# A change to a kernel

A Trainium2 kernel in raw Bass. Each change is traced through the code before it is run; then its result is given, and at the end why.

## The inputs

From the reference program:

~~~python
kernel_name = 'mk_decoder_postln_d1_seqx_r8_951b7f'
~~~

The reference program's inputs, by name, type and shape:

~~~text
x: float32 [32, 64, 256]
ctx_512: float32 [32, 64, 64]
L0_attn_Wq: float32 [256, 256]
L0_attn_Wk: float32 [256, 256]
L0_attn_Wv: float32 [256, 256]
L0_attn_Wg: float32 [256, 256]
L0_attn_Wp: float32 [256, 256]
L0_xattn_Wq: float32 [2048, 256]
L0_xattn_w_kc_q: float32 [16, 128, 192]
L0_xattn_w_kc_kv: float32 [16, 128, 64]
L0_xattn_W_qr: float32 [16, 192, 64]
L0_xattn_W_kr: float32 [16, 64, 64]
L0_xattn_Wo: float32 [256, 2048]
L0_ffn_gate_weight: float32 [32, 256]
L0_ffn_gate_up_proj: float32 [32, 192, 256]
L0_ffn_down_proj: float32 [32, 256, 96]
L0_ffn_layer_alpha: float32 []
~~~

## The kernel

This version passes the check below. Parts that the changes do not touch are left out, as marked.

~~~python
from contextlib import ExitStack
import numpy as np
import concourse.bass as bass
from concourse import mybir
F32 = mybir.dt.float32
F32R = mybir.dt.float32r
I32 = mybir.dt.int32
ALU = mybir.AluOpType
ACT = mybir.ActivationFunctionType
AX = mybir.AxisListType.X
P = 128
D = 256
KC = D // P
SEQ = 64
TOKENS = 32 * SEQ
TILES = 4
BT = TILES * P
BLOCKS = TOKENS // BT
SEQS = BT // SEQ
PAIRS = 8
DC = 64
DQ = 192
HALF = DQ // 2
EXPERTS = 32
INTER = 96
TOPK = 8
TAU = 0.05
GROUP = 4
ROWS = GROUP * INTER // P
SHARE = INTER // ROWS
GROUPS = EXPERTS // GROUP
GW = GROUP * INTER
LN_EPS = 1e-5
RMS_EPS = float(np.finfo(np.float32).eps)
RSQRT_SEED = 1597463007.0
def build(nc, a, out, c_dram):
    ctx = ExitStack()
    sb = lambda stack, name, shape, dt=F32: stack.enter_context(nc.sbuf_tensor(name, shape, dt))
    sem = lambda name: ctx.enter_context(nc.semaphore(name))
# ... lines 40 to 57 left out
    qkgv = sb(att, "qkgv", [P, PAIRS, BT])
    lq = sb(att, "lq", [P, PAIRS, BT])
    u_w = sb(att, "u_w", [P, PAIRS, D])
    roped = sb(att, "roped", [P, 2, 4, BT])
    kv = sb(att, "kv", [P, SEQS, DC])
    kt = sb(att, "kt", [P, SEQS, DC])
    bd = sb(att, "bd", [P, SEQS, P])
    bdT = sb(att, "bdT", [P, SEQS, P])
    prod = sb(att, "prod", [P, 4, BT])
    x1 = sb(att, "x1", [P, TILES, D])
# ... lines 68 to 87 left out
    at = flat[:, 0:2048].rearrange("p (k r s) -> p k r s", k=2, s=P)
    ct = flat[:, 2048:3072].rearrange("p (r s) -> p r s", s=P)
    raw_wq = lq[:, :, :].rearrange("p r n -> p (r n)").rearrange("p (h c) -> p h c", h=16)
    raw_kcq = flat[:, 0:3072].rearrange("p (h q) -> p h q", h=16)
    x2f = x2T_all[:, :, :].rearrange("p c n -> p (c n)")
    l_qr = x2f[:, 0:2048].rearrange("p (r k n) -> p r k n", r=PAIRS, k=4)
    r_kr = x2f[:, 2048:2560].rearrange("p (r n) -> p r n", r=PAIRS)
    raw_wo = x2f.rearrange("p (h n) -> p h n", h=16)
    raw_kv = prod[:, 0:2, :].rearrange("p a n -> p (a n)").rearrange("p (h d) -> p h d", h=16)
    raw_w = [w.rearrange("p (c n) -> p c n", n=D)
             for w in (prod[:, 2, :], prod[:, 3, :], roped[:, 1, 2, :], roped[:, 1, 3, :])]
# ... lines 99 to 120 left out
    GU = KC * 2 * GW
    def gate_up(w, kc, gu, j):
        o = (kc * 2 + gu) * GW + j * P
        return w[:, o:o + P]
    def down(w, j, m):
        o = GU + j * D + m * P
        return w[:, o:o + P]
    ps = ctx.enter_context(nc.psum_tensor("ps", [P, 8, 512], F32))
    bank = lambda i: ps[:, i, :]
    KV_BANKS = (3, 5)
    LOGITS = ps[:, 5, 0:TILES * EXPERTS]
    m_bank = lambda g, h: 4 + (g + h) % 2
    q_bank = lambda p, h: (6 if p < PAIRS - 1 else 2, 7)[h]
    LAST_LOGITS = ps[:, 4, 0:TILES * EXPERTS]
    s_ident, s_tables = sem("ident_loaded"), sem("tables_loaded")
# ... lines 136 to 158 left out
    s_q, s_rp, s_rope = sem("q_big_in_psum"), sem("rope_products_ready"), sem("roped_ready")
    s_qr, s_lq = sem("latent_q_in_psum"), sem("latent_q_ready")
    s_sc, s_sub, s_exp, s_nrm = sem("xscores_in_psum"), sem("shifted_ready"), sem("exp_ready"), sem("weights_ready")
    s_tp, s_at = sem("weightsT_in_psum"), sem("weightsT_ready")
    s_av, s_ct = sem("latent_ctx_in_psum"), sem("latent_ctx_ready")
# ... lines 164 to 181 left out
    class Own:
        def __init__(self, eng, s):
            self.eng, self.s, self.n = eng, s, 0
        def step(self, ins):
            ins.then_inc(self.s, 1)
            self.n += 1
            return self.n
        def need(self, n=None):
            self.eng.wait_ge(self.s, self.n if n is None else n)
        def restart(self):
            self.need()
            self.eng.sem_clear(self.s)
            self.n = 0
    def split_matmuls(pe, dst, l_hi, l_lo, r_hi, r_lo, first, last, check=False):
        pe.matmul(dst, l_hi, r_hi, start=first, stop=False, skip_group_check=check)
        pe.matmul(dst, l_hi, r_lo, start=False, stop=False, skip_group_check=check)
        return pe.matmul(dst, l_lo, r_hi, start=False, stop=last, skip_group_check=check)
    def rsqrt(dve, own, value, y, t, half=None):
        own.need()
        own.step(dve.tensor_scalar(y.bitcast(I32), value.bitcast(I32), -0.5, RSQRT_SEED, ALU.mult, ALU.add))
        for _ in range(3):
            own.need()
            if half is not None:
                own.step(dve.scalar_tensor_tensor(out=t, in0=y, scalar=half, in1=y, op0=ALU.mult, op1=ALU.mult))
            else:
                own.step(dve.tensor_tensor(t, y, y, ALU.mult))
                own.need()
# ... lines 209 to 211 left out
    STEPS = 2 * BLOCKS * ROWS
    NB = 2 * BLOCKS
    def place(k):
        return k // (BLOCKS * ROWS) % 2, k // ROWS % BLOCKS, k % ROWS
    cols = lambda n: slice(n * BT, (n + 1) * BT)
    def over_groups(eng, body):
        body(0, True, False)
        with eng.Fori(0, GROUPS // 2 - 2) as i:
            body(i + 1, False, False)
        body(GROUPS // 2 - 1, False, True)
    C_BANKS = (6, 7, 5, 4)
    def turn_c(pe, n):
        if n == LAST:
            pe.wait_ge(s_c, BLOCKS)
        else:
            pe.wait_ge(s_kept, 32 * LAST + 1)
        for t in range(TILES):
            src = rt[:, 3, t, :] if n == LAST else c_all[:, TILES * n + t, :]
            mm = pe.transpose(ps[0:EXPERTS, C_BANKS[n], t * P:(t + 1) * P], src, ident[:])
        mm.then_inc(s_ctp, 1)
    def cT_out(act, n):
        act.wait_ge(s_q, 24 * BLOCKS)
        act.wait_ge(s_ctp, n + 1)
        act.activation(cT[0:EXPERTS, cols(n)], ps[0:EXPERTS, C_BANKS[n], :], ACT.Copy).then_inc(s_cT, 1)
    def y_hi_out(act, n):
        src = x2T[:] if n == LAST else x2T_all[:, :, cols(n)]
        if n == LAST:
            act.wait_ge(s_x2T, 4 * BLOCKS)
        else:
            act.wait_ge(s_q, 24 * BLOCKS)
            act.wait_ge(s_kept, 32 * LAST + 1)
        act.activation(y_hi[:, :, cols(n)], src, ACT.Copy).then_inc(s_yhi, 1)
    def y_lo_out(pool, n):
        src = x2T[:] if n == LAST else x2T_all[:, :, cols(n)]
        pool.wait_ge(s_yhi, n + 1)
        pool.tensor_tensor(y_lo[:, :, cols(n)], src, y_hi[:, :, cols(n)].bitcast(F32), ALU.subtract).then_inc(s_ylo, 1)
    def f_hi_out(act, w, part):
        s = slice(part * 768, (part + 1) * 768)
        act.activation(f_hi[:, w, s], f_raw[:, w, s], ACT.Copy).then_inc(s_fhi, 1)
    def f_lo_out(pool, w, g):
        pool.wait_ge(s_fhi, g * 3 + 3)
        pool.tensor_tensor(f_lo[:, w], f_raw[:, w], f_hi[:, w].bitcast(F32), ALU.subtract).then_inc(s_flo, 1)
    F_PARTS = 6
    F_LO_STEPS = (5, 15)
    def f_lo_part(dve, w, g, part):
        dve.wait_ge(s_fhi, g * 3 + part // 2 + 1)
        s = slice(part * 384, (part + 1) * 384)
        ins = dve.tensor_tensor(f_lo[:, w, s], f_raw[:, w, s], f_hi[:, w, s].bitcast(F32), ALU.subtract)
        if part == F_PARTS - 1:
            ins.then_inc(s_flo, 1)
    def h_lo_out(eng, done, k, used=True):
        eng.wait_ge(s_hhi, done + 1)
        if used:
            eng.wait_ge(s_d, done - 2)
        if eng is nc.gpsimd and k == POOL_STEP:
            eng.wait_ge(s_hlo, done)
        eng.tensor_tensor(h_lo[:, k % 3], hc[:, k % 2], h_hi[:, k % 3].bitcast(F32), ALU.subtract).then_inc(s_hlo, 1)
    TURN_C = 7
    X2_STEP, LOGITS_STEP, ROUTE_STEPS = 0, 1, (1, 2, 3, 4, 5, 6)
    FINAL_BANKS = (4, 4, 0, 2)
    POOL_STEP = 17
    FINAL_STEP = 18
    def final_sum(n):
        f = FINAL_BANKS[n]
        return ps[:, f:f + 2, :].rearrange("p k (t d) -> p (k t) d", d=D)
    def ffn_scalar(act, x2T_out):
        def body(it, first, last):
            base = it * STEPS
            def hi(k):
                act.wait_ge(s_hc, base + k + 1)
                if not first or k >= 3:
                    act.wait_ge(s_d, base + k - 2)
                act.activation(h_hi[:, k % 3], hc[:, k % 2], ACT.Copy).then_inc(s_hhi, 1)
            for k in range(STEPS):
                act.wait_ge(s_g, base + k + 1)
# ... lines 287 to 317 left out
        def final_apply(n):
            y = final_sum(n)
            act.wait_ge(s_scale, n + 1)
            for t in range(2 if n == LAST else TILES):
                act.activation(res[:, n, t], y[:, t], ACT.Identity, bias=fscale[:, n, 1, t:t + 1],
                               scale=fscale[:, n, 0, t:t + 1]).then_inc(s_res, 1)
        over_groups(act, body)
    def ffn_pool(pool):
        y_lo_out(pool, LAST)
        for k in range(POOL_STEP, STEPS):
            h_lo_out(pool, (GROUPS // 2 - 1) * STEPS + k, k)
    def ffn_sync(sp, keep_x2):
        def load(w, g):
            sp.dma_start(f_raw[:, w, 0:GU], a["L0_ffn_gate_up_proj"][g]).then_inc(s_fload[w], 16)
            sp.dma_start(f_raw[:, w, GU:], a["L0_ffn_down_proj"][g]).then_inc(s_fload[w], 16)
        def load_c(w, g, n):
            rows = c_dram[g, :, cols(n)].unsqueeze(1).broadcast_to((GROUP, SHARE, BT))
            sp.dma_start(cb[:, w, cols(n)], rows).then_inc(s_cb[w][n], 16)
        def store_c(n):
            sp.wait_ge(s_cT, n + 1)
            sp.dma_start(c_dram.rearrange("g e t -> (g e) t")[:, cols(n)], cT[0:EXPERTS, cols(n)]).then_inc(s_cdram, 16)
            sp.wait_ge(s_cdram, 16 * n + 16)
            load_c(0, 0, n)
            load_c(1, 1, n)
# ... lines 342 to 364 left out
    def ffn_vector(dve, own, shift_logits, route):
        dve.sem_inc(s_acc, 1)
        def final_norm(n, part):
            y = final_sum(n)
            own.need()
            if part == 0:
                dve.wait_ge(s_ft, n + 1)
                for t in range(TILES):
                    own.step(dve.bn_stats(fst[:, t, :], y[:, t]))
            else:
                for t in range(TILES):
                    own.step(dve.bn_aggr(fmv[:, t, :], fst[:, t, :]))
# ... lines 377 to 383 left out
        def body(it, first, last):
            base = it * STEPS
            def lo(k):
                h_lo_out(dve, base + k, k, not first or k >= 3)
            def accumulate(nb):
                n = nb % BLOCKS
                if first and nb == LAST:
                    dve.wait_ge(s_kept, 32 * LAST + 17)
                dve.wait_ge(s_d, base + ROWS * (nb + 1))
                dve.wait_ge(s_acc, it * NB + nb + 1)
                dve.tensor_tensor(acc[:, :, cols(n)], acc[:, :, cols(n)], ps[:, 6:8, :], ALU.add).then_inc(s_acc, 1)
            for k in range(STEPS):
                if (k - 5) % ROWS == 0 and (not first or k >= 5):
# ... lines 397 to 433 left out
    def ffn_tensor(pe, turn_x2, logits):
        def body(it, first, last):
            base = it * STEPS
            def up(k):
# ... lines 438 to 444 left out
                if first and k == 0:
                    pe.wait_ge(s_sub, 8 * BLOCKS)
                if first and k == 1:
                    pe.wait_ge(s_at, 4 * BLOCKS)
# ... lines 449 to 455 left out
            def dn(k):
                w, n, j = place(k)
                pe.wait_ge(s_hlo, base + k + 1)
                if first and k == 0:
                    pe.wait_ge(s_r2, 4 * BLOCKS)
                    pe.wait_ge(s_x2T, 4 * BLOCKS)
                if j == 0:
                    pe.wait_ge(s_acc, it * NB + k // ROWS + 1)
                for m in range(KC):
                    mm = split_matmuls(pe, bank(6 + m), down(f_hi[:, w], j, m), down(f_lo[:, w], j, m),
                                       h_hi[:, k % 3], h_lo[:, k % 3], j == 0, j == ROWS - 1)
                mm.then_inc(s_d, 1)
            def turn_out(n):
# ... lines 469 to 474 left out
                for t in range(TILES):
                    for m in range(KC):
                        c = n * BT + t * P
                        mm = pe.transpose(ps[:, f + t // 2, (t % 2) * D + m * P:(t % 2) * D + (m + 1) * P],
                                          acc[:, m, c:c + P], ident[:])
                mm.then_inc(s_ft, 1)
# ... lines 481 to 504 left out
    LAST = BLOCKS - 1
    def over_blocks(eng, linear, pairs, cross):
        linear(0)
        pairs(0, False, True)
        with eng.Fori(0, LAST - 1) as b:
            cross(b, True)
            pairs(b + 1, True, True)
        cross(LAST - 1, True)
        pairs(LAST, True, False)
        cross(LAST, False)
    @block.sync
    def _(sp):
        def load_x(b):
            sp.dma_start(xb[:], a["x"][b]).then_inc(s_xb, 16)
        def load_kv(b):
            for h in range(2):
                sp.dma_start(kv[64 * h:64 * h + 64, :, :], a["ctx_512"][b]).then_inc(s_kv, 16)
# ... lines 522 to 532 left out
        sp.wait_ge(s_wlo, 4)
        sp.dma_start(raw_kv, a["L0_xattn_w_kc_kv"]).then_inc(s_raw3, 16)
        for dst, name in ((ropeq[:], "ropeq"), (rev_index[:], "rev_index"), (gate_w[:], "L0_ffn_gate_weight")):
            sp.dma_start(dst, a[name]).then_inc(s_tables, 16)
        sp.dma_start(alpha[:], a["L0_ffn_layer_alpha"].broadcast_to((P, 1))).then_inc(s_tables, 16)
        sp.wait_ge(s_mps, PAIRS // 2)
        sp.dma_start(raw_wo, a["L0_xattn_Wo"]).then_inc(s_raw3, 16)
        def keep_x2(b):
            sp.wait_ge(s_x2T, 4 * b + 4)
            sp.dma_start(x2T_all[:, :, bass.ts(b, BT)], x2T[:]).then_inc(s_kept, 16)
        def keep_c(b):
            sp.wait_ge(s_c, b + 1)
            sp.dma_start(c_all[:, bass.ts(b, TILES), :], rt[:, 3, :, :]).then_inc(s_kept, 16)
        def next_kv(b):
            sp.wait_ge(s_bd, 2 * b + 2)
            load_kv(b + 1)
        def next_x(b):
            sp.wait_ge(s_r1, 2 * b + 2)
            load_x(b + 1)
# ... lines 552 to 562 left out
    def _(pool):
# ... lines 564 to 567 left out
        def rope_kv(b):
            pool.wait_ge(s_kv, 32 * b + 32)
            for lo, src in ((0, 32), (32, 0)):
                sink = ropek[:, 1, lo:lo + 32].unsqueeze(1).broadcast_to((P, SEQS, 32))
                pool.tensor_tensor(kt[:, :, lo:lo + 32], kv[:, :, src:src + 32], sink, ALU.mult).then_inc(s_kprod, 1)
            pool.wait_ge(s_kprod, 3 * b + 2)
            pool.tensor_tensor(kv[:], kv[:], cosk, ALU.mult).then_inc(s_kprod, 1)
        def diagonal(b):
            pool.wait_ge(s_kprod, 3 * b + 3)
            for h in range(2):
                r = slice(64 * h, 64 * h + 64)
                if h:
                    pool.wait_ge(s_bd, 2 * b + 1)
                pool.tensor_tensor(bd[r, :, 64 * h:64 * h + 64], kv[r], kt[r], ALU.add).then_inc(s_bd, 1)
            pool.wait_ge(s_bd, 2 * b + 2)
        def linear(b):
            rope_kv(b)
            diagonal(b)
        def pairs(b, later, following):
            if later:
                pool.wait_ge(s_uo, 4 * b)
            for p in range(PAIRS):
                for k in range(2):
                    pool.wait_ge(s_rp, 24 * b + 3 * p + k + 1)
                    if p >= 2 and k == 0:
                        pool.wait_ge(s_qr, 8 * b + p - 1)
                    pool.tensor_tensor(roped[:, p % 2, k], prod[:, 2 * k], prod[:, 2 * k + 1], ALU.add)\
                        .then_inc(s_rope, 1)
        def cross(b, following):
            if following:
                rope_kv(b + 1)
                pool.wait_ge(s_seqfree, b + 1)
                diagonal(b + 1)
            else:
                for n in range(LAST):
                    y_lo_out(pool, n)
                    if n == 0:
                        f_lo_out(pool, 0, 0)
        over_blocks(pool, linear, pairs, cross)
        ffn_pool(pool)
    @block.scalar
    def _(act):
        def squares(b):
            act.wait_ge(s_xb, 16 * b + 16)
            for t in range(TILES):
                act.activation(xn[:, t], xb[:, t], ACT.Square, accum_out=ss[:, t:t + 1]).then_inc(s_ss, 1)
        def xT_hi_out(b, m, s_in, s_done):
            act.wait_ge(s_in, 2 * b + m + 1)
            act.activation(xT_hi[:, m], bank((6, 7)[m]), ACT.Copy).then_inc(s_done, 1)
        def tanh(b, i):
            act.wait_ge(s_pj, 8 * b + i + 1)
            act.activation(qkgv[:, (0, 1, 2, 3, 6, 7, 4, 5)[i]], bank(6 + i % 2), ACT.Tanh, scale=0.5).then_inc(s_th, 1)
        def x2T_out(b, t, f):
            act.wait_ge(s_x2t, 4 * b + t + 1)
            if t == 0:
                act.wait_ge(s_kept, 32 * b + 1)
            act.activation(x2T[:, :, t * P:(t + 1) * P],
                           ps[:, f, 0:KC * P].rearrange("p (c s) -> p c s", c=KC), ACT.Copy).then_inc(s_x2T, 1)
        def bdT_out(b, i):
            act.wait_ge(s_bdt, 2 * b + i + 1)
            act.activation(bdT[:, 4 * i:4 * i + 4, :].rearrange("p s n -> p (s n)"), bank(KV_BANKS[i]), ACT.Copy)\
                .then_inc(s_bdT, 1)
        def a_hi_out(k):
            p, kc = k // KC, k % KC
            act.wait_ge(s_aps, k + 1)
            act.activation(a_hi[:, kc, p, :], ps[:, k % 4, 0:384], ACT.Copy).then_inc(s_ahi, 1)
        def linear(b):
            squares(b)
            def w_hi_out(i):
                act.wait_ge(s_raw0[i], 16)
                act.activation(w_hi[:, i], raw_w[i], ACT.Copy).then_inc(s_whi, 1)
            w_hi_out(0)
            xT_hi_out(b, 0, s_xt, s_xthi)
            xT_hi_out(b, 1, s_xt, s_xthi)
            for i in range(1, 4):
                w_hi_out(i)
            tanh(b, 0)
            tanh(b, 1)
            for g in range(PAIRS // 2):
                act.wait_ge(s_mps, g + 1)
                for h in range(2):
                    act.activation(m_w[64 * h:64 * h + 64, 2 * g:2 * g + 2, :],
                                   ps[64 * h:64 * h + 64, m_bank(g, h), :].rearrange("p (r n) -> p r n", r=2),
                                   ACT.Copy).then_inc(s_m, 1)
            for i in range(2, 6):
                tanh(b, i)
            for k in range(4):
                a_hi_out(k)
            tanh(b, 6)
            tanh(b, 7)
            for k in range(4, 16):
                a_hi_out(k)
            for i in range(PAIRS // 2):
                act.wait_ge(s_ups, i + 1)
                act.activation(u_w[:, 2 * i:2 * i + 2, :], bank(4 + i % 2).rearrange("p (r d) -> p r d", d=D), ACT.Copy)\
                    .then_inc(s_u, 1)
            xT_hi_out(b, 0, s_x1t, s_x1hi)
            xT_hi_out(b, 1, s_x1t, s_x1hi)
            bdT_out(b, 0)
            bdT_out(b, 1)
        def pairs(b, later, following):
            act.wait_ge(s_x1, 4 * b + 4)
            if later:
                x2T_out(b - 1, 2, 5)
            else:
                act.activation(x1[:], xn[:], ACT.Copy).then_inc(s_x1c, 1)
            for p in range(PAIRS):
                act.wait_ge(s_qr, 8 * b + p + 1)
                for h in range(2):
                    for th in range(2):
                        r = 64 * (h ^ th)
                        ins = act.activation(lq[64 * h:64 * h + 64, p, 256 * th:256 * th + 256],
                                             ps[r:r + 64, q_bank(p, h), 0:256], ACT.Copy)
                ins.then_inc(s_lq, 1)
                if later and p == 0:
                    x2T_out(b - 1, 3, 2)
                    act.activation(x1[:], xn[:], ACT.Copy).then_inc(s_x1c, 1)
                if later and p == 2:
                    act.wait_ge(s_lsub, b)
                    act.activation(rt[:, 1], rt[:, 0], ACT.Exp).then_inc(s_lexp, 1)
                if following and p == 1:
                    act.wait_ge(s_x1c, b + 1)
                    squares(b + 1)
        def cross(b, following):
            n = b + 1
            def expo(t):
                for i in range(2):
                    w = e[:, t % 2, i * 512:(i + 1) * 512]
                    act.wait_ge(s_sub, 8 * b + 2 * t + i + 1)
                    act.activation(w, w, ACT.Exp).then_inc(s_exp, 1)
            def turned(t):
                act.wait_ge(s_tp, 4 * b + t + 1)
                act.activation(at[:, t % 2], ps[:, 2:4, :].rearrange("p k (r s) -> p (k r) s", s=P), ACT.Copy)\
                    .then_inc(s_at, 1)
            def context(t):
                for h in range(2):
                    act.wait_ge(s_av, 8 * b + 2 * t + h + 1)
                    act.activation(ct[:, :, 64 * h:64 * h + 64], bank(4 + h).rearrange("p (r s) -> p r s", s=SEQ),
                                   ACT.Copy).then_inc(s_ct, 1)
            xout = lambda t: x2T_out(b, t, 5 if following else 7)
            if following:
                xT_hi_out(n, 0, s_xt, s_xthi)
                xT_hi_out(n, 1, s_xt, s_xthi)
                expo(0)
                tanh(n, 0)
                tanh(n, 1)
                turned(0)
                expo(1)
                tanh(n, 2)
                context(0)
                tanh(n, 3)
                expo(2)
                tanh(n, 4)
                turned(1)
                tanh(n, 5)
                context(1)
                tanh(n, 6)
                expo(3)
                tanh(n, 7)
                turned(2)
                context(2)
                xout(0)
                turned(3)
                xout(1)
                context(3)
                xT_hi_out(n, 0, s_x1t, s_x1hi)
                xT_hi_out(n, 1, s_x1t, s_x1hi)
                bdT_out(n, 0)
                bdT_out(n, 1)
            else:
                for m in range(LAST):
                    cT_out(act, m)
                expo(0)
                turned(0)
                expo(1)
                context(0)
                y_hi_out(act, 0)
                expo(2)
                turned(1)
                context(1)
                act.wait_ge(s_fload[0], 32)
                f_hi_out(act, 0, 0)
                turned(2)
                expo(3)
                context(2)
                f_hi_out(act, 0, 1)
                turned(3)
                f_hi_out(act, 0, 2)
                xout(0)
                context(3)
                xout(1)
                y_hi_out(act, 1)
                y_hi_out(act, 2)
        over_blocks(act, linear, pairs, cross)
        ffn_scalar(act, x2T_out)
    @block.vector
    def _(dve):
        own = Own(dve, s_own_v)
        bc = lambda x, n: x.unsqueeze(2).broadcast_to((P, x.shape[1], n))
        def norm_rows(src, t0, n, s_done):
            for t in range(t0, t0 + n):
                own.step(dve.bn_stats(stats[:, t, :], src[:, t]))
            own.need()
            for t in range(t0, t0 + n):
                own.step(dve.bn_aggr(mv[:, t, :], stats[:, t, :]))
            own.need()
            val, y, w = (nt[:, k, t0:t0 + n] for k in range(3))
            own.step(dve.tensor_scalar(val, mv[:, t0:t0 + n, 1], LN_EPS, None, ALU.add))
            if n == 1:
                own.step(dve.tensor_scalar(half, mv[:, t0:t0 + n, 1], LN_EPS, -0.5, ALU.add, ALU.mult))
            rsqrt(dve, own, val, y, w, half if n == 1 else None)
            own.need()
            for t in range(t0, t0 + n):
                dve.tensor_scalar(src[:, t], src[:, t], mv[:, t, 0:1], nt[:, 1, t:t + 1], ALU.subtract, ALU.mult)\
                    .then_inc(s_done, 1)
        def rms(b):
            dve.wait_ge(s_ss, 4 * b + 4)
            own.need()
            own.step(dve.tensor_scalar(nt[:, 0], ss, 1.0 / D, RMS_EPS, ALU.mult, ALU.add))
            rsqrt(dve, own, nt[:, 0], nt[:, 1], nt[:, 2])
            own.need()
            for t in range(TILES):
                dve.tensor_scalar(xn[:, t], xb[:, t], nt[:, 1, t:t + 1], None, ALU.mult).then_inc(s_xn, 1)
        def xT_lo_out(b, m, s_in, s_done):
            dve.wait_ge(s_in, 2 * b + m + 1)
            dve.tensor_tensor(xT_lo[:, m], bank(6 + m), xT_hi[:, m].bitcast(F32), ALU.subtract).then_inc(s_done, 1)
        def silu(b, i):
            dve.wait_ge(s_th, 8 * b + i + 1)
            dst = qkgv[:, (0, 1, 2, 3, 6, 7)[i]]
            dve.scalar_tensor_tensor(out=dst, in0=dst, scalar=1.0, in1=bank(6 + i % 2), op0=ALU.add, op1=ALU.mult)\
                .then_inc(s_pa, 1)
        def masked(b):
            dve.wait_ge(s_st, b + 1)
            dve.tensor_tensor(st[:].rearrange("p (t n) -> p t n", n=P), bank(6).rearrange("p (t n) -> p t n", n=P),
                              mask[:].unsqueeze(1).broadcast_to((P, TILES, P)), ALU.mult).then_inc(s_sm, 1)
        def gated(b, m):
            dve.wait_ge(s_ot, 2 * b + m + 1)
            dve.scalar_tensor_tensor(out=gT[:, m], in0=gT[:, m], scalar=1.0, in1=bank((7, 6)[m]),
                                     op0=ALU.add, op1=ALU.mult).then_inc(s_og, 1)
        def residual1(b, i):
            dve.wait_ge(s_y, 2 * b + i + 1)
            dve.scalar_tensor_tensor(
                out=xn[:, 2 * i:2 * i + 2], in0=bank(7 - i).rearrange("p (t n) -> p t n", n=D), scalar=1.0 / 16,
                in1=xb[:, 2 * i:2 * i + 2], op0=ALU.mult, op1=ALU.add).then_inc(s_r1, 1)
        def norm1(b):
            dve.wait_ge(s_r1, 2 * b + 2)
            own.need()
            norm_rows(xn, 0, TILES, s_x1)
        def a_lo_out(k):
            p, kc = k // KC, k % KC
            dve.wait_ge(s_ahi, k + 1)
            dve.tensor_tensor(a_lo[:, kc, p, :], ps[:, k % 4, 0:384], a_hi[:, kc, p, :].bitcast(F32), ALU.subtract)\
                .then_inc(s_alo, 1)
        def linear(b):
            rms(b)
            def w_lo_out(i):
                dve.wait_ge(s_whi, i + 1)
                dve.tensor_tensor(w_lo[:, i], raw_w[i], w_hi[:, i].bitcast(F32), ALU.subtract).then_inc(s_wlo, 1)
# ... lines 826 to 851 left out
        def times(dst, src, table):
            return dve.tensor_tensor(
                t64(dst), t64(bank(src)), ropeq[:, table, :].unsqueeze(1).broadcast_to((P, SEQS, SEQ)), ALU.mult)
        def pairs(b, later, following):
            own.need()
            for p in range(PAIRS):
# ... lines 858 to 860 left out
                for k in range(3):
                    if k < 2:
# ... lines 863 to 866 left out
                        times(prod[:, 2 * k + 1], f + 1 - k, 2 * k + 1).then_inc(s_rp, 1)
                    else:
                        if p >= 2:
                            dve.wait_ge(s_qr, 8 * b + p - 1)
# ... lines 871 to 882 left out
        def shift(b, t):
# ... lines 884 to 887 left out
            for i in range(2):
                dve.wait_ge(s_sc, 8 * b + 2 * t + i + 1)
                sc = heads(bank(i))
                m = mx[:, t % 2, 8 * i:8 * i + 8]
# ... lines 892 to 894 left out
                dve.tensor_tensor(heads(e[:, t % 2, i * 512:(i + 1) * 512]), sc, bc(m, SEQ), ALU.subtract)\
                    .then_inc(s_sub, 1)
        def normalise(b, t, halves=(0, 1)):
            for i in halves:
                dve.wait_ge(s_exp, 8 * b + 2 * t + i + 1)
                w = heads(e[:, t % 2, i * 512:(i + 1) * 512])
                own.need()
                own.step(dve.tensor_reduce(sm[:, 0, 8 * i:8 * i + 8], w, AX, ALU.add))
                own.need()
                own.step(dve.reciprocal(sm[:, 1, 8 * i:8 * i + 8], sm[:, 0, 8 * i:8 * i + 8]))
                own.need()
                dve.tensor_tensor(w, w, bc(sm[:, 1, 8 * i:8 * i + 8], SEQ), ALU.mult).then_inc(s_nrm, 1)
        def residual2(b, t, f):
            dve.wait_ge(s_uo, 4 * b + t + 1)
            if t == 0:
                dve.wait_ge(s_x1c, b + 1)
            dve.tensor_tensor(x1[:, t], ps[:, f, 0:D], x1[:, t], ALU.add).then_inc(s_r2, 1)
        def norm2(b, t):
            dve.wait_ge(s_r2, 4 * b + t + 1)
            own.need()
            norm_rows(x1, t, 1, s_x2)
        r0, r1, r2, r3 = (rt[:, k] for k in range(4))
        row = lambda k: rs[:, k, :]
        rb = lambda k: bc(row(k), EXPERTS)
        def tt(o, x, y, op):
            own.need()
            own.step(dve.tensor_tensor(o, x, y, op))
        def red(o, x, op):
            own.need()
            own.step(dve.tensor_reduce(o, x, AX, op))
        def shift_logits(b, place):
            lg = place.rearrange("p (t x) -> p t x", x=EXPERTS)
            dve.wait_ge(s_lg, b + 1)
            red(row(0), lg, ALU.max)
            own.need()
            dve.tensor_tensor(r0, lg, rb(0), ALU.subtract).then_inc(s_lsub, 1)
        def route(b, part):
# ... lines 932 to 967 left out
            elif part == 4:
# ... lines 969 to 973 left out
                tt(r2, r2, r1, ALU.add)
            else:
                red(row(0), r2, ALU.add)
                own.need()
# ... lines 978 to 983 left out
        def cross(b, following):
            n = b + 1
            if following:
# ... lines 987 to 1017 left out
                norm2(b, 2)
            else:
                shift(b, 0)
                normalise(b, 0)
                shift(b, 1)
                normalise(b, 1)
                shift(b, 2)
                residual2(b, 0, 6)
                normalise(b, 2)
                shift(b, 3)
                residual2(b, 1, 6)
                normalise(b, 3)
                norm2(b, 0)
                norm2(b, 1)
                residual2(b, 2, 6)
                norm2(b, 2)
                residual2(b, 3, 6)
                norm2(b, 3)
        over_blocks(dve, linear, pairs, cross)
        ffn_vector(dve, own, shift_logits, route)
    @block.tensor
    def _(pe):
        def turn_x(b, m, s_in, s_done):
            for t in range(TILES):
                pe.wait_ge(s_in, 4 * b + t + 1)
                mm = pe.transpose(ps[:, 6 + m, t * P:(t + 1) * P], xn[:, t, m * P:(m + 1) * P], ident[:])
            mm.then_inc(s_done, 1)
        def projection(b, i):
            w, m = (0, 1, 2, 3)[i // 2], i % 2
            if i == 0:
                pe.wait_ge(s_xtlo, 2 * b + 2)
            if i >= 2:
                pe.wait_ge(s_pa, 6 * b + i - 1)
            if w == 2:
                for t in (2 * m, 2 * m + 1):
                    s = slice(t * P, (t + 1) * P)
                    for kc in range(KC):
                        mm = split_matmuls(pe, ps[:, 6 + m, (t % 2) * D:(t % 2 + 1) * D], xT_hi[:, kc, s],
                                           xT_lo[:, kc, s], w_hi[:, w, kc, :], w_lo[:, w, kc, :],
                                           kc == 0, kc == KC - 1)
            else:
                s = slice(m * P, (m + 1) * P)
                for kc in range(KC):
                    mm = split_matmuls(pe, bank(6 + m), w_hi[:, w, kc, s], w_lo[:, w, kc, s], xT_hi[:, kc, :],
                                       xT_lo[:, kc, :], kc == 0, kc == KC - 1)
            mm.then_inc(s_pj, 1)
        def self_scores(b):
            pe.wait_ge(s_th, 8 * b + 7)
            for t in range(TILES):
                s = slice(t * P, (t + 1) * P)
                for kc in range(KC):
                    mm = pe.matmul(ps[:, 6, s], kT[:, kc, s], qT[:, kc, s], start=kc == 0, stop=kc == KC - 1)
            mm.then_inc(s_st, 1)
        def self_context(b, m):
            if m == 0:
                pe.wait_ge(s_th, 8 * b + 8)
                pe.wait_ge(s_pa, 6 * b + 6)
                pe.wait_ge(s_sm, b + 1)
            for t in range(TILES):
                s = slice(t * P, (t + 1) * P)
                mm = pe.matmul(ps[:, 7 - m, s], v[:, t, m * P:(m + 1) * P], st[:, s], start=True, stop=True)
            mm.then_inc(s_ot, 1)
        def attn_out(b, i):
            pe.wait_ge(s_og, 2 * b + 2)
            for t in (2 * i, 2 * i + 1):
                for kc in range(KC):
                    mm = pe.matmul(ps[:, 7 - i, (t % 2) * D:(t % 2 + 1) * D], gT[:, kc, t * P:(t + 1) * P],
                                   wp[:, kc, :], start=kc == 0, stop=kc == KC - 1)
            mm.then_inc(s_y, 1)
        def turn_kv(b, i, f):
            pe.wait_ge(s_bd, 2 * b + 2)
            for q in range(4 * i, 4 * i + 4):
                mm = pe.transpose(ps[:, f, (q % 4) * P:(q % 4 + 1) * P], bd[:, q, :], ident[:])
            mm.then_inc(s_bdt, 1)
        def fold_m():
            pe.wait_ge(s_raw2, 2 * 16)
            for g in range(PAIRS // 2):
                if g >= 2:
                    pe.wait_ge(s_m, 2 * g - 2)
                for p in (2 * g, 2 * g + 1):
                    for k in range(4):
                        for h in range(2):
                            r = slice(64 * h, 64 * h + 64)
                            o = (p % 2 * 4 + k) * DC
                            mm = pe.matmul(ps[r, m_bank(g, h), o:o + DC], l_qr[r, p, k, :], r_kr[r, p, :],
                                           start=True, stop=True)
                mm.then_inc(s_mps, 1)
        def fold_a(k0, k1):
            pe.wait_ge(s_raw1, 32)
            for k in range(k0, k1):
                p, kc = k // KC, k % KC
                if k >= 4:
                    pe.wait_ge(s_alo, k - 3)
                o = ps[:, k % 4, 0:384]
                l = [raw_wq[:, 2 * p + h, kc * P:(kc + 1) * P] for h in range(2)]
                for h in range(2):
                    mm = pe.matmul(o.rearrange("p (k n) -> p k n", k=3)[:, :, 64 * h:64 * h + 64], l[h],
                                   raw_kcq[:, 2 * p + h, :].rearrange("p (k n) -> p k n", k=3),
                                   start=True, stop=True)
                mm.then_inc(s_aps, 1)
        def fold_u():
            pe.wait_ge(s_raw3, 32)
            pe.wait_ge(s_m, PAIRS)
            for i in range(PAIRS // 2):
                if i >= 2:
                    pe.wait_ge(s_u, i - 1)
                for p in (2 * i, 2 * i + 1):
                    for h in range(2):
                        mm = pe.matmul(ps[64 * h:64 * h + 64, 4 + i % 2, (p % 2) * D:(p % 2 + 1) * D],
                                       raw_kv[:, 2 * p + h, :], raw_wo[:, 2 * p + h, :], start=True, stop=True)
                mm.then_inc(s_ups, 1)
        def turn_x2(b, t, f):
            pe.wait_ge(s_x2, 4 * b + t + 1)
            for m in range(KC):
                mm = pe.transpose(ps[:, f, m * P:(m + 1) * P], x1[:, t, m * P:(m + 1) * P], ident[:])
            mm.then_inc(s_x2t, 1)
        def logits(b, place):
            pe.wait_ge(s_x2T, 4 * b + 4)
            for t in range(TILES):
                for kc in range(KC):
                    mm = pe.matmul(place[:, t * EXPERTS:(t + 1) * EXPERTS], x2T[:, kc, t * P:(t + 1) * P],
                                   gate_w[:, kc, :], start=kc == 0, stop=kc == KC - 1)
            mm.then_inc(s_lg, 1)
        def linear(b):
            pe.wait_ge(s_ident, 16)
            turn_x(b, 0, s_xn, s_xt)
            turn_x(b, 1, s_xn, s_xt)
            pe.wait_ge(s_wlo, 1)
            projection(b, 0)
            projection(b, 1)
            fold_m()
            pe.wait_ge(s_wlo, 4)
            for i in range(2, 6):
                projection(b, i)
            fold_a(0, 4)
            projection(b, 6)
            projection(b, 7)
            fold_a(4, 8)
            self_scores(b)
            fold_a(8, 12)
            self_context(b, 0)
            self_context(b, 1)
            fold_a(12, 16)
            pe.wait_ge(s_const, 3 * 16)
            attn_out(b, 0)
            attn_out(b, 1)
            fold_u()
            turn_x(b, 0, s_x1, s_x1t)
            turn_x(b, 1, s_x1, s_x1t)
            pe.wait_ge(s_u, PAIRS // 2)
            pe.wait_ge(s_alo, PAIRS * KC)
            turn_kv(b, 0, KV_BANKS[0])
            turn_kv(b, 1, KV_BANKS[1])
            pe.wait_ge(s_tables, 4 * 16)
            pe.sem_inc(s_kept, 1)
        def pairs(b, later, following):
            def latent_q(p):
                if p == 0:
                    pe.wait_ge(s_bdT, 2 * b + 2)
                if p >= 1:
                    pe.wait_ge(s_lq, 8 * b + p)
                for k in range(4):
                    if k < 2:
                        pe.wait_ge(s_rope, 16 * b + 2 * p + k + 1)
                    elif k == 2:
                        pe.wait_ge(s_rp, 24 * b + 3 * p + 3)
                    if k < 3:
                        pe.nop(nofuse=True)
                    for h in range(2):
                        for th in range(2):
                            i = slice(64 * h, 64 * h + 64)
                            r = 64 * (h ^ th)
                            mm = pe.matmul(ps[r:r + 64, q_bank(p, h), 0:256], m_w[i, p, k * DC:(k + 1) * DC],
                                           roped[i, p % 2, k, 256 * th:256 * th + 256], start=k == 0, stop=k == 3)
                mm.then_inc(s_qr, 1)
            pe.wait_ge(s_x1lo, 2 * b + 2)
            for p in range(PAIRS):
                if p == 1:
                    pe.wait_ge(s_bdT, 2 * b + 2)
                if later and p == 1:
                    turn_x2(b - 1, 2, 5)
                    pe.wait_ge(s_r2, 4 * b)
                    pe.wait_ge(s_ct, 8 * b)
                if p >= 2:
                    pe.wait_ge(s_rp, 24 * b + 3 * p - 3)
                if later and p == 2:
                    turn_x2(b - 1, 3, 2)
                if later and p == 3:
                    logits(b - 1, LOGITS)
                for k in range(3):
                    if later and k == 2 and p in (1, 2):
                        pe.wait_ge(s_x2T, 4 * b - 2 + p)
                    if later and k == 2 and p == 3:
                        pe.wait_ge(s_lsub, b)
                    s = slice(k * P, (k + 1) * P)
                    for kc in range(KC):
                        mm = split_matmuls(pe, bank(3 * (p % 2) + k), a_hi[:, kc, p, s], a_lo[:, kc, p, s],
                                           xT_hi[:, kc, :], xT_lo[:, kc, :], kc == 0, kc == KC - 1)
                    mm.then_inc(s_q, 1)
                if p >= 1:
                    latent_q(p - 1)
            latent_q(PAIRS - 1)
        def cross(b, following):
            n = b + 1
            def scores(t):
                pe.wait_ge(s_rp, 24 * b + 24)
                for p in range(PAIRS):
                    if t >= 1 and p % 4 == 0:
                        pe.wait_ge(s_sub, 8 * b + 2 * t - 1 + p // 4)
                    if t == 0:
                        pe.wait_ge(s_lq, 8 * b + p + 1)
                    for h in range(2):
                        mm = pe.matmul(ps[64 * h:64 * h + 64, p // 4, (p % 4) * P:(p % 4 + 1) * P],
                                       lq[:, p, t * P + 64 * h:t * P + 64 * h + 64], bdT[:, 2 * t + h, :],
                                       start=True, stop=True)
                    if p % 4 == 3:
                        mm.then_inc(s_sc, 1)
            def turn(t):
                for p in range(PAIRS):
                    if p % 4 == 0:
                        pe.wait_ge(s_nrm, 8 * b + 2 * t + p // 4 + 1)
                    mm = pe.transpose(ps[:, 2 + p // 4, (p % 4) * P:(p % 4 + 1) * P], e[:, t % 2, p * P:(p + 1) * P],
                                      ident[:])
                mm.then_inc(s_tp, 1)
            def context(t):
                pe.wait_ge(s_at, 4 * b + t + 1)
                if following and t >= 1:
                    pe.wait_ge(s_r2, 4 * b + t)
                if not following and t == 0:
                    pe.wait_ge(s_cT, LAST)
                for h in range(2):
                    if following and t == 3 and h == 1:
                        pe.wait_ge(s_x2T, 4 * b + 2)
                    if not following and t >= 1:
                        pe.wait_ge(s_ct, 8 * b + 2 * t)
                    pe.matmul(bank(4 + h), bd[:, 2 * t + h, :], at[:, t % 2, :, 64 * h:64 * h + 64],
                              start=True, stop=True).then_inc(s_av, 1)
            def project(t):
                f = 4 if following else 6
                pe.wait_ge(s_ct, 8 * b + 2 * t + 2)
                if not following and t >= 1:
                    pe.wait_ge(s_r2, 4 * b + t)
                for p in range(PAIRS):
                    mm = pe.matmul(ps[:, f, 0:D], ct[:, p, :], u_w[:, p, :], start=p == 0, stop=p == PAIRS - 1)
                mm.then_inc(s_uo, 1)
            def xout(t):
                if following:
                    pe.wait_ge(s_ct, 8 * b + 6)
                if t >= 1:
                    pe.wait_ge(s_x2T, 4 * b + t)
                turn_x2(b, t, 5 if following else 7)
            if following:
                pe.wait_ge(s_lq, 8 * b + 7)
                turn_x(n, 0, s_xn, s_xt)
                pe.wait_ge(s_lq, 8 * b + 8)
                turn_x(n, 1, s_xn, s_xt)
                scores(0)
                projection(n, 0)
                projection(n, 1)
                scores(1)
                turn(0)
                projection(n, 2)
                context(0)
                projection(n, 3)
                scores(2)
                projection(n, 4)
                turn(1)
                project(0)
                projection(n, 5)
                context(1)
                projection(n, 6)
                scores(3)
                projection(n, 7)
                turn(2)
                project(1)
                self_scores(n)
                context(2)
                self_context(n, 0)
                self_context(n, 1)
                xout(0)
                turn(3)
                attn_out(n, 0)
                project(2)
                attn_out(n, 1)
                xout(1)
                context(3)
                pe.drain().then_inc(s_seqfree, 1)
                project(3)
                turn_x(n, 0, s_x1, s_x1t)
                turn_x(n, 1, s_x1, s_x1t)
                pe.wait_ge(s_at, 4 * b + 4)
                turn_kv(n, 0, KV_BANKS[0])
                pe.wait_ge(s_ct, 8 * b + 8)
                turn_kv(n, 1, KV_BANKS[1])
            else:
                pe.wait_ge(s_lq, 8 * b + 7)
                turn_c(pe, 0)
                pe.wait_ge(s_lq, 8 * b + 8)
                turn_c(pe, 1)
                pe.wait_ge(s_rp, 24 * b + 24)
                turn_c(pe, 2)
                scores(0)
                scores(1)
                turn(0)
                context(0)
                scores(2)
                turn(1)
                project(0)
                context(1)
                scores(3)
                turn(2)
                project(1)
                context(2)
                turn(3)
                project(2)
                xout(0)
                context(3)
                xout(1)
                project(3)
        over_blocks(pe, linear, pairs, cross)
        ffn_tensor(pe, turn_x2, logits)
    ctx.close()
def _constants():
    f = np.float32
    c = {"ident": np.eye(P, dtype=f)}
    j, i = np.arange(P)[:, None], np.arange(P)[None, :]
    c["mask"] = ((j // SEQ == i // SEQ) & (j <= i)).astype(f)
    def table(dim):
        inv = (f(1.0) / np.power(f(10000.0), np.arange(0, dim, 2, dtype=f) / f(dim))).astype(f)
        ang = np.repeat(np.arange(SEQ, dtype=f)[:, None] * inv[None, :], 2, axis=1)
        return np.sin(ang).astype(f), np.cos(ang).astype(f)
    sin, cos = table(DQ)
    low, high = np.arange(0, 64), np.arange(64, 96)
    rows = np.stack([cos[:, low], -sin[:, low], cos[:, low + HALF], sin[:, low + HALF],
                     np.concatenate([cos[:, high], cos[:, high + HALF]], 1),
                     np.concatenate([sin[:, high + HALF], -sin[:, high]], 1)])
    c["ropeq"] = np.ascontiguousarray(np.tile(rows.transpose(2, 0, 1), (2, 1, 1))).astype(f)
    sin, cos = table(DC)
    sin = np.concatenate([-sin[:, :32], sin[:, 32:]], 1)
    c["ropek"] = np.ascontiguousarray(np.tile(np.stack([cos, sin], axis=1), (2, 1, 1))).astype(f)
    c["rev_index"] = np.tile(np.arange(EXPERTS, 0, -1, dtype=f)[None], (P, 1))
    return c
def kernel(**inputs):
    import concourse.bacc as bacc
    from concourse.bass_utils import run_bass_kernel_spmd as run
    x = {k: np.asarray(v) for k, v in inputs.items()}
    tiles = lambda w: w.reshape(-1, P, w.shape[-1]).transpose(1, 0, 2)
    order = np.r_[0:64, 96:160, 64:96, 160:192, 160:192, 64:96]
    lay = {
# ... lines 1367 to 1385 left out
    aps = {n: nc.dram_tensor("in_" + n, v.shape, mybir.dt.from_np(v.dtype), kind="ExternalInput").ap()
           for n, v in arrays.items()}
    out = nc.dram_tensor("out", (BLOCKS, P, TILES, D), F32, kind="ExternalOutput").ap()
    c_dram = nc.dram_tensor("routing", (GROUPS, GROUP, TOKENS), F32).ap()
# ... lines 1390 to 1393 left out
~~~

## The check

Each version is built for the chip and then run in the instruction-level simulator with its race detector on. The run must end, and the outputs must be finite and agree with the reference within bounds. A version can fail by a data race, a semaphore race, a deadlock, NaN or inf, wrong values, a read of memory that it has not written, or a refusal by the build. The simulator fills memory that was never written with NaN and refuses most reads of bytes that still belong to an earlier tile.

## Change 1, to the kernel above

~~~diff
--- before.py
+++ after.py
@@ -673,12 +673,8 @@
                 act.activation(x1[:], xn[:], ACT.Copy).then_inc(s_x1c, 1)
             for p in range(PAIRS):
                 act.wait_ge(s_qr, 8 * b + p + 1)
-                for h in range(2):
-                    for th in range(2):
-                        r = 64 * (h ^ th)
-                        ins = act.activation(lq[64 * h:64 * h + 64, p, 256 * th:256 * th + 256],
-                                             ps[r:r + 64, q_bank(p, h), 0:256], ACT.Copy)
-                ins.then_inc(s_lq, 1)
+                act.activation(lq[:, p].rearrange("p (h n) -> p h n", h=2),
+                               ps[:, q_bank(p, 0)::q_bank(p, 1) - q_bank(p, 0), 0:256], ACT.Copy).then_inc(s_lq, 1)
                 if later and p == 0:
                     x2T_out(b - 1, 3, 2)
                     act.activation(x1[:], xn[:], ACT.Copy).then_inc(s_x1c, 1)
@@ -1221,17 +1217,22 @@
             n = b + 1
             def scores(t):
                 pe.wait_ge(s_rp, 24 * b + 24)
-                for p in range(PAIRS):
-                    if t >= 1 and p % 4 == 0:
-                        pe.wait_ge(s_sub, 8 * b + 2 * t - 1 + p // 4)
-                    if t == 0:
-                        pe.wait_ge(s_lq, 8 * b + p + 1)
-                    for h in range(2):
-                        mm = pe.matmul(ps[64 * h:64 * h + 64, p // 4, (p % 4) * P:(p % 4 + 1) * P],
-                                       lq[:, p, t * P + 64 * h:t * P + 64 * h + 64], bdT[:, 2 * t + h, :],
-                                       start=True, stop=True)
-                    if p % 4 == 3:
-                        mm.then_inc(s_sc, 1)
+                if t >= 1:
+                    pe.wait_ge(s_sub, 8 * b + 2 * t)
+                pe.nop(nofuse=True)
+                for j in range(PAIRS):
+                    if t == 0 and j < 4:
+                        pe.wait_ge(s_lq, 8 * b + 5 + j)
+                        pe.nop(nofuse=True)
+                    for r in (0, 1) if j < 7 else (1, 0):
+                        p, h, i = (j + 4 * r) % 8, r ^ (t // 2), slice(64 * r, 64 * r + 64)
+                        for odd in range(2):
+                            o = p % 4 * P + 64 * (h)
+                            c = 256 * h + t % 2 * P + 64 * odd
+                            mm = pe.matmul(ps[64 * odd:64 * odd + 64, p // 4, o:o + 64], lq[i, p, c:c + 64],
+                                           bdT[i, 2 * t + odd, i], start=True, stop=True)
+                        if j == 7:
+                            mm.then_inc(s_sc, 1)
             def turn(t):
                 for p in range(PAIRS):
                     if p % 4 == 0:
~~~

### Trace

1. The diff, hunk by hunk.
   - ACT `pairs`: four 64-partition copies into `lq[..., p, ...]` become one 128-partition copy from `ps[:, q_bank(p, 0)::step, 0:256]`, still with one `s_lq` increment per `p`.
   - PE `scores(t)`: 16 matmuls with K=128, N=128 become 32 with K=64, N=64. They go to PSUM banks 0 and 1; the `s_sub` and `s_lq` waits are regrouped, nops are added, and the two `s_sc` increments move to `j == 7`.

2. ACT operand. For p=0..6, `q_bank` is (6, 7), so the slice is `6::1` over 8 banks: banks 6 and 7. For p=7 it is (2, 7), so `2::5` gives banks 2 and 7. The source is [128, 2, 256]. `lq[:, p]` is [128, 512], rearranged to [128, 2, 256]. The shapes agree, both start at partition 0, later dims stay inside the partition, and the dtype is fp32. The Trainium skill on PSUM lets ScalarE read PSUM, and its advanced-details page notes several banks in one instruction. The operand is legal.

3. What does the new `lq` hold? `latent_q` writes head `h`, token half `th`, at `ps[r:r + 64, q_bank(p, h), 0:256]` with `r = 64 * (h ^ th)`. The old copy moved that to partitions 64h, columns 256th. The new copy keeps the partitions and uses column block `h`. Partition half r, column block h now holds head h, token half r^h. For example, partitions 64-127, block 0 hold head 0, tokens 256-511. Every reader must follow this layout.

4. Does `scores` follow it? It sets `h = r ^ (t // 2)` and `c = 256 * h + t % 2 * P + 64 * odd`.
   - t=0, r=0: h=0, c=0 and 64, which are head 0, tokens 0-127.
   - t=0, r=1: h=1, c=256 and 320 on partitions 64-127; th = 1^1 = 0, which is head 1, tokens 0-127.
   - t=2, r=0: h=1, c=256; th=1, which is head 1, tokens 256 onward.
   - t=3, r=1: h = 1^1 = 0, c=128 and 192; th=1, which is head 0, tokens 384-511.
   All match. `raw_wq` also aliases `lq`, but `fold_a` reads it before the first `pairs`, and no printed line writes it later.

5. Is the key block right when head h sits on partition half r different from h? `load_kv` loads the same `a["ctx_512"][b]` into both halves, and `ropek` is tiled twice. `diagonal` puts `kv+kt` in both diagonal blocks, and `turn_kv` transposes the whole. So `bdT[i, s, i]` is the same 64×64 key matrix for r=0 and r=1. The off-diagonal blocks formerly contributed zeros; dropping them changes nothing. Each block was written through `bdT_out`, and `pairs` waits on `s_bdT`.

6. Output coverage. The address is partitions `64 * odd`, bank `p // 4`, columns `p % 4 * 128 + 64h`, width 64. Each p is met at j=p with r=0 and at j=(p+4)%8 with r=1. p=5, for example, is met at j=5 (r=0) and j=1 (r=1), giving both values of h. The old 128×128 block is filled completely, so the `shift` read finds no old data. Every matmul has `start=True, stop=True`, so one group's clear of written-bits breaks no other group.

7. `s_lq` waits at t=0. j=0 touches p=0 and 4 and waits for 8b+5; j=1 takes 8b+6; j=3 touches p=3 and 7 and waits for 8b+8. For j≥4 all eight are done. ACT increments in p order. Enough, and ACT's `pairs` needs nothing from `scores`, so no cycle arises.

8. `s_sub` waits. The old maximum at t was 8b+2t, from p=4; the new code takes it at the start. For t=1 this is 8b+2, reached after both halves of `shift(b, 0)`, which rest on `s_sc` 8b+1 and 8b+2, both posted by `scores(0)`. In the last `cross`, `scores(0)` then `scores(1)` run back to back, while DVE does `shift(b, 0)` first. No deadlock follows from the printed lines.

9. `s_sc` order. Bank 0 gets r=0 for j=0..3 and r=1 for j=4..7; bank 1 gets the rest. At j=7 the order is (1, 0): r=1 gives p=3, bank 0's last block, first increment; r=0 gives p=7, bank 1's last block, second increment. The TensorE page says matmuls start and complete in program order, so the first increment covers all of bank 0. DVE's `bank(i)` with 8b+2t+i+1 therefore reads a finished bank, and PE then touches only bank 1.

10. Row tiles. The Trainium skill on PSUM warns that two TensorE writes from different row tiles into one bank × quadrant collide. Within j=0..3, r=0 goes to bank 0 and r=1 to bank 1, so neighbours differ. At j=3 to j=4, r=1 (p=7) and r=0 (p=4) both go to bank 1. The nearest pair writes partitions 64-127 then 0-63, which are different quadrants. However, j=3 r=1 odd=1 and j=4 r=0 odd=1 share partitions 64-127 with one matmul between them and no wait. Columns are disjoint. The same-quadrant matmuls can overlap on silicon if tiles run concurrently, so this stays a real risk; whether the simulator tracks it the printed lines do not show.

11. Other neighbours. j=6 to j=7 keeps r=1 on bank 0, then r=0 on bank 1. Between consecutive `scores`, the `s_sub` wait plus nop stands before the first matmul. At t=0 the `s_rp` 24b+24 wait keeps DVE's reads of banks 0 and 1 ahead. Rewriting `lq` in the next `pairs` needs a later `s_qr`, posted by the same in-order PE after `scores`. Those accesses are ordered.

12. Forecast. Layout, counts, coverage and increment order all close. The riskiest access is the bank 1 handover between row tiles at j=3 to j=4: addresses are disjoint and completion is in order, but a bank conflict check could object. A pass is the likelier result, with a PSUM conflict as the main alternative.

Verdict before the run: it passes the check (chance of passing: 72 in 100).

### Result

The version failed with a data race.

~~~text
PsumBankConflict: PSUM bank conflict (core 0): PE WRITE(ps) and the earlier PE WRITE(ps) both use PSUM bank 1, partitions 0-31, and nothing orders them: the earlier instruction is PE instruction #515 and engine PE is only synchronized with PE instructions through #492. PSUM collision: two Tensor Engine matmuls from different row tiles (stationary operands at SBUF partitions 64 and 0, tiling mode 64x64) write the same PSUM bank quadrant (partitions 0-63 and 0-63) without ordering. The PE array runs different row tiles of one tiling mode concurrently; on trn2 this is NRT error 1004 (PSUM_COLLISION) at 4 or more fp32 columns per matmul and silently wrong sums at 1-2 columns.
Prior Instruction I-4765 :  PE Matmult out=[dt.float32@ps_set+960:[[4096, 64], [1, 64]]] in=[dt.float32@bdT_set+65600:[[1024, 64], [1, 64]], dt.float32@lq_set+265984:[[4096, 64], [1, 64]]] start_tensor_calc=True stop_tensor_calc=True tile_size=(64, 64) tile_position=(64, 0) 
Current Instruction I-4767 :  PE Matmult out=[dt.float32@ps_set+512:[[4096, 64], [1, 64]]] in=[dt.float32@bdT_set:[[1024, 64], [1, 64]], dt.float32@lq_set+2048:[[4096, 64], [1, 64]]] start_tensor_calc=True stop_tensor_calc=True tile_size=(64, 64) tile_position=(0, 0) 
~~~

## Trying a fix

Step 10 found this fault. The message's row tiles 64 and 0 in bank 1 are its `j` 3-to-4 handover with `odd` 0: `ps_set+960` is `p=7`, `ps_set+512` is `p=4`. PE must wait for its own completed `j == 3` matmuls, which covers bank 0 too.

~~~diff
--- before.py
+++ after.py
@@ -161,4 +161,5 @@
     s_sc, s_sub, s_exp, s_nrm = sem("xscores_in_psum"), sem("shifted_ready"), sem("exp_ready"), sem("weights_ready")
     s_tp, s_at = sem("weightsT_in_psum"), sem("weightsT_ready")
+    s_half = sem("xscores_half_in_psum")
     s_av, s_ct = sem("latent_ctx_in_psum"), sem("latent_ctx_ready")
     s_uo, s_r2, s_x2 = sem("xattn_out_in_psum"), sem("xattn_residual_ready"), sem("x2_ready")
@@ -1225,4 +1226,7 @@
                         pe.wait_ge(s_lq, 8 * b + 5 + j)
                         pe.nop(nofuse=True)
+                    if j == 4:
+                        pe.wait_ge(s_half, 4 * b + t + 1)
+                        pe.nop(nofuse=True)
                     for r in (0, 1) if j < 7 else (1, 0):
                         p, h, i = (j + 4 * r) % 8, r ^ (t // 2), slice(64 * r, 64 * r + 64)
@@ -1234,4 +1238,6 @@
                         if j == 7:
                             mm.then_inc(s_sc, 1)
+                    if j == 3:
+                        mm.then_inc(s_half, 1)
             def turn(t):
                 for p in range(PAIRS):
~~~

The last `j == 3` matmul posts `s_half` on completion, and both banks change row tile only after PE has waited for it. Each call of `scores` adds one, so `4 * b + t + 1` is exact, and the next increment follows the wait. The producer precedes the wait, so no deadlock arises. Between calls `s_sub` already gives the order. One semaphore more, and a fault in later blocks that the early stop hid, are the remaining risks. Chance of passing: 88 in 100.

The patched version passed the check.

The run confirms that a completion wait between `j == 3` and `j == 4` removes the conflict, and that the counts of `s_half` hold. The sentence on `s_sub` between calls is true only for `t >= 1`: `scores(0)` does not wait for it, and there the order with the block before comes from the `s_nrm` waits of `turn(3)`, which follow the `s_sc` increments of `scores(3)`. It says nothing of a chip, where the patched version was not run. The patch cures the fault and keeps the K=64 split and the single ACT copy. It gives up any overlap of matmuls across that handover and takes one more semaphore. The nop after the new wait was not tested alone.

## Why change 1 failed

The deciding rule is on the Trainium skill's PSUM page, and the message repeats it: different row tiles may not write the same quadrant of one bank at the same time, and software must order them. Disjoint columns do not help. Before the change each matmul of `scores` used all 128 rows of `lq`, so there were no two row tiles. The hazard is one of the chip too: that page measured error 1004 at 4 or more columns, and these matmuls write 64.

The trace in hindsight. Step 10 reached the handover and called it a real risk, yet ended with "whether the simulator tracks it the printed lines do not show". It named the odd=1 pair. The odd=0 pair, equally one matmul apart, is issued first and is the one reported. The step named neither that pair nor the like handover of bank 0 from r=0 at j=3 to r=1 at j=4, which has no wait either.

Step 12 then weighed "addresses are disjoint and completion is in order" as a defence. The rule cited in step 10 works by bank and quadrant, and orderly completion does not keep concurrent tiles apart. With no wait between j=3 and j=4, the fault followed from the cited rule. Completion order does help once a wait exists: it lets the one increment of `s_half` in the patched version cover both banks.

The printed `latent_q` shows another safe pattern: its row tile is `64 * h` and its bank is `q_bank(p, h)`, so two row tiles never share a bank there.

To carry over. When matmuls use different row tiles, as after a K=128 matmul is split into two K=64 ones, list the PSUM bank and output partitions of each row tile through the whole loop; if a bank passes from one row tile to the other on the same quadrants, look between them for a wait on the completion of the earlier tile's matmuls, since disjoint columns and issue order do not suffice.
